# A change to a kernel

A Trainium2 kernel in raw Bass. Each change is traced through the code before it is run; then its result is given, and at the end why.

## The inputs

From the reference program:

~~~python
kernel_name = 'mk_perceiver_d1_seqx_r4_75c85e'
~~~

The reference program's inputs, by name, type and shape:

~~~text
x: float32 [2, 64, 256]
ctx_1024: float32 [2, 1024, 256]
L0_xattn_Wq: float32 [256, 256]
L0_xattn_Wk: float32 [256, 256]
L0_xattn_Wv: float32 [256, 256]
L0_xattn_gru_wih: float32 [768, 256]
L0_xattn_gru_whh: float32 [768, 256]
L0_xattn_gru_bih: float32 [768]
L0_xattn_gru_bhh: float32 [768]
L0_xattn_slot_norm_w: float32 [256]
L0_xattn_input_norm_w: float32 [256]
L0_ffn_Wg: float32 [256, 8]
L0_ffn_bg: float32 [8]
L0_ffn_W1: float32 [8, 256, 1024]
L0_ffn_b1: float32 [8, 1024]
L0_ffn_W2: float32 [8, 1024, 256]
L0_ffn_b2: float32 [8, 256]
L0_ffn_gamma: float32 [256]
L0_ffn_beta: float32 [256]
~~~

## The kernel

This version passes the check below. Parts that the changes do not touch are left out, as marked.

~~~python
from contextlib import ExitStack
import concourse.bass as bass
from concourse import mybir
F32 = mybir.dt.float32
I32 = mybir.dt.int32
U32 = mybir.dt.uint32
ALU = mybir.AluOpType
ACT = mybir.ActivationFunctionType
AX_X = mybir.AxisListType.X
P = 128
RSQRT_SEED = 1597463007.0
PI = 3.1415927410125732
class Steps:
    def __init__(self, sem):
        self.sem, self.base, self.local, self.turn, self.per_turn = sem, 0, 0, None, 0
# ... lines 16 to 24 left out
        self.base, self.local, self.turn, self.per_turn = self.base + self.local, 0, turn, per_turn
    def leave(self, turns):
        assert self.local == self.per_turn, (self.local, self.per_turn)
        self.base, self.local, self.turn = self.base + turns * self.per_turn, 0, None
def perceiver_layer(nc, x, ctx, attn_w, gru_w, expert_w, cols, rows, b2, out):
    B, M, D = ctx.shape
    T = x.shape[0]
    K = T // B
    C = D // P
    E = expert_w.shape[0]
    MT = M // P
    FC = (expert_w.shape[2] // (2 * C)) // P
    FF = FC * P
    G = 3 * C
    TURNS = 3
    HEADS = 16
    DK = D // HEADS
    RMS_EPS, SUM_EPS, LN_EPS, GATE_EPS = 1e-6, 1e-6, 1e-5, 1e-8
    SCALE = float(D) ** -0.5
    assert T == P and B == 2 and C == 2
    W_SLOT, W_IN = 0, C
    B_IH = 2 * C
    B_HH = B_IH + G
    B1 = B_HH + G
    WG = B1 + E * FC
    NCOLS = WG + C * E
    R_IN, R_BG, R_GAMMA, R_BETA = 0, D, D + E, 2 * D + E
    NROWS = 3 * D + E
    assert cols.shape[1] == NCOLS and rows.shape[1] == NROWS
    with ExitStack() as stack:
        def sb(name, shape, dt=F32):
# ... lines 56 to 62 stand in the diff
                n = 1
                for k in shape[1:]:
                    n *= k
                assert at[0] + n <= area.shape[1]
                view = area[:, at[0]:at[0] + n]
                at[0] += n
                if len(shape) == 3:
                    view = view.rearrange("p (a b) -> p a b", a=shape[1])
# ... lines 71 to 77 stand in the diff
        w_qk = sb("w_qk", [P, C, D])
        w_vi = sb("w_vi", [P, C, G * P])
        colv = sb("colv", [P, NCOLS])
        rowv = sb("rowv", [P, NROWS])
        b2s = sb("b2s", [E, D])
        xs = sb("xs", [P, D])
        xn = sb("xn", [P, D])
        ident = sb("ident", [P, P])
        ones = sb("ones", [P, P])
# ... lines 87 to 107 stand in the diff
        ms_v = sb("ms_v", [P, MT])
        ms_y = sb("ms_y", [P, MT])
        ms_a = sb("ms_a", [P, MT])
        r_ctx = sb("r_ctx", [P, B, MT])
        st6 = sb("st6", [P, 6])
        mv = sb("mv", [P, 2])
        s_v = sb("s_v", [P, 1])
# ... lines 115 to 121 stand in the diff
        ang = later([P, P])
        mixw = later([P, P])
        row_sum = sb("row_sum", [P, 1])
        row_inv = sb("row_inv", [P, 1])
        x2 = later([P, D])
        xf_t = later([P, C, T])
        gl = later([P, E])
        g8 = later([P, 8])
        gneg = later([P, 1])
        gsum = later([P, 1])
        ginv = later([P, 1])
        gtop = later([P, 8])
        gix = sb("gix", [P, 8], U32)
        gixf = later([P, 8])
        iota = sb("iota", [P, E])
        pick = later([P, 2, E])
        cw = later([P, E])
        cw_t = sb("cw_t", [E, P])
        h_t = later([P, 4, T])
        acc = later([P, D])
        fin = later([P, D])
        x_in, cols_in, rows_in, b2_in = sem("x_in"), sem("cols_in"), sem("rows_in"), sem("b2_in")
        aw_in, gw_in = sem("aw_in"), sem("gw_in")
        ctx_in = [sem(f"ctx_in{b}") for b in range(B)]
        expert_in = [sem(f"expert_in{e}") for e in range(E)]
        out_done = sem("out_done")
        pool_step, consts_ready = sem("pool_step"), sem("consts_ready")
        vec_step = sem("vec_step")
        ln_ready = sem("ln_ready")
        ctx_sq = sem("ctx_sq")
        r_ready = sem("r_ready")
        ctx_n_act, ctx_n_vec = sem("ctx_n_act"), sem("ctx_n_vec")
        pair_t = sem("pair_t")
        pair_act, pair_vec = sem("pair_act"), sem("pair_vec")
# ... lines 156 to 177 stand in the diff
            sem("ang_ready"), sem("sin_ready"), sem("sin2_ready"), sem("mix_exp"), sem("mix_ready"))
        mixed = sem("mixed")
        xf_ready = sem("xf_ready")
        gate_raw, gate_ready, gate_exp, cw_ready, cw_turned, cw_t_ready, bias2 = (
            sem("gate_raw"), sem("gate_ready"), sem("gate_exp"), sem("cw_ready"), sem("cw_turned"),
            sem("cw_t_ready"), sem("bias2"))
# ... lines 184 to 201 stand in the diff
        def pair_act_count(j):
            return j // 2 + 1
        def pair_vec_count(j):
            return (j + 1) // 2
        block = stack.enter_context(nc.Block())
        @block.sync
# ... lines 208 to 217 stand in the diff
                sp.dma_start(w1w2[:, e, :], expert_w[e]).then_inc(expert_in[e], 16)
            sp.wait_ge(fin_ready, 1)
            sp.dma_start(out[:, :], fin[:, :]).then_inc(out_done, 16)
            sp.wait_ge(out_done, 16)
        @block.gpsimd
        def _(pool):
            def diagonal(m, base):
                return pool.affine_select(out=m[:, :], in_=m[:, :], compare_op=ALU.not_equal, fill=1.0,
                                          base=base, pattern=[[-1, P]], channel_multiplier=1)
            pool.memset(ident[:, :], 0.0).then_inc(pool_step, 1)
# ... lines 228 to 245 stand in the diff
                act.wait_ge(ctx_in[b], 16)
                for t in range(1, MT, 2):
                    last = act.activation(squares_at(b, t), context_tile(b, t), ACT.Square,
                                          accum_out=ms[:, b, t:t + 1])
# ... lines 250 to 274 stand in the diff
            act.activation(mixw[:, :], mixw[:, :], ACT.Exp).then_inc(mix_exp, 1)
            act.wait_ge(gate_ready, 1)
            act.activation(gl[:, :], gl[:, :], ACT.Exp, bias=gneg[:, 0:1], accum_out=gsum[:, 0:1])\
               .then_inc(gate_exp, 1)
            for n in range(E * FC):
                act.wait_ge(hidden, n + 1)
                if n >= 4:
                    act.wait_ge(down_done, n - 3)
                act.activation(h_t[:, n % 4, :], bank[n % 4][:, 0:T], ACT.Gelu,
# ... lines 284 to 293 stand in the diff
                for c in range(C):
                    last = pe.matmul(bank[7][:, i * D:(i + 1) * D], aw[:, 0, c, i * P:(i + 1) * P],
                                     aw[:, 1, c, :], start=(c == 0), stop=(c == C - 1))
            last.then_inc(w_qk_done, 1)
            def turn_pair(j):
                b, t = divmod(2 * j, MT)
                pe.wait_ge(ctx_n_vec, b * MT // 2 + t // 2 + 1)
                pe.wait_ge(ctx_n_act, b * MT // 2 + t // 2 + 1)
                if j >= 3:
                    if (j - 3) % 2:
                        pe.wait_ge(pair_vec, pair_vec_count(j - 3))
                    else:
                        pe.wait_ge(pair_act, pair_act_count(j - 3))
                for c in range(C):
                    for k in range(2):
                        o = (2 * c + k) * P
                        last = pe.transpose(bank[pair_banks[j % 3]][:, o:o + P],
                                            ctx_n[:, b, t + k, c * P:(c + 1) * P], ident[:, :])
                last.then_inc(pair_t, 1)
            for j in range(PAIRS // 2):
# ... lines 314 to 321 stand in the diff
            last.then_inc(w_vi_done, 1)
            for j in range(PAIRS // 2, PAIRS):
                turn_pair(j)
# ... lines 325 to 385 stand in the diff
            pe.wait_ge(consts_ready, CONSTS)
            pe.wait_ge(red_ready, 1)
            pe.matmul(bank[7][0:DK, 0:P], red[:, :], same_slot[:, :], start=True, stop=True).then_inc(m_raw, 1)
            pe.wait_ge(m_ready, 1)
            pe.matmul(bank[7][:, P:2 * P], m_t[:, :], m_t[:, :], start=True, stop=True).then_inc(ang_raw, 1)
            pe.wait_ge(mix_ready, 1)
            pe.matmul(bank[6][:, 0:D], mixw[:, :], xn[:, :], start=True, stop=True).then_inc(mixed, 1)
            pe.wait_ge(ln_ready, 3)
            for c in range(C):
                last = pe.transpose(bank[7][:, c * T:(c + 1) * T], xn[:, c * P:(c + 1) * P], ident[:, :])
            last.then_inc(x_t, 1)
            pe.wait_ge(xf_ready, 1)
            for c in range(C):
                last = pe.matmul(bank[6][:, 0:E], xf_t[:, c, :], colv[:, WG + c * E:WG + (c + 1) * E],
                                 start=(c == 0), stop=(c == C - 1))
            last.then_inc(gate_raw, 1)
            def up(n):
                e, f = divmod(n, FC)
                if f == 0:
                    pe.wait_ge(expert_in[e], 16)
                if n >= 4:
                    pe.wait_ge(gelu_done, n - 3)
                for c in range(C):
                    last = pe.matmul(bank[n % 4][:, 0:T], w1w2[:, e, c * FF + f * P:c * FF + (f + 1) * P],
                                     xf_t[:, c, :], start=(c == 0), stop=(c == C - 1))
                last.then_inc(hidden, 1)
            def down(n):
                e, f = divmod(n, FC)
# ... lines 414 to 416 left out
                o = C * FF + f * D
                last = pe.matmul(bank[4 + e % 2][:, 0:D], h_t[:, n % 4, :], w1w2[:, e, o:o + D],
                                 start=(f == 0), stop=(f == FC - 1))
                last.then_inc(down_done, 1)
            LAG = 2
            for n in range(E * FC + LAG):
# ... lines 423 to 426 left out
                if n == 6:
                    pe.wait_ge(cw_ready, 1)
                    pe.transpose(bank[7][0:E, 256:256 + P], cw[:, :], ident[:, :]).then_inc(cw_turned, 1)
                if n == 8:
                    pe.wait_ge(cw_t_ready, 1)
                    pe.wait_ge(b2_in, 16)
                    pe.matmul(bank[6][:, 256:256 + D], cw_t[:, :], b2s[:, :], start=True, stop=True)\
                      .then_inc(bias2, 1)
        @block.vector
        def _(dve):
            steps = Steps(vec_step)
            def step(instruction):
                dve.wait_ge(vec_step, steps.count(steps.after(instruction)))
            def rsqrt(mean, scale, eps, v, y, a, result):
                step(dve.tensor_scalar(v, mean, scale, eps, ALU.mult, ALU.add))
                step(dve.tensor_scalar(y.bitcast(I32), v.bitcast(I32), -0.5, RSQRT_SEED, ALU.mult, ALU.add))
                for last in (False, False, True):
                    step(dve.tensor_tensor(a, y, y, ALU.mult))
                    step(dve.scalar_tensor_tensor(out=a, in0=a, scalar=-0.5, in1=v, op0=ALU.mult, op1=ALU.mult))
                    step(dve.scalar_tensor_tensor(out=result if last else y, in0=a, scalar=1.5, in1=y,
                                                  op0=ALU.add, op1=ALU.mult))
            def layernorm_stats(src):
                step(dve.bn_stats(st6[:, :], src))
                step(dve.bn_aggr(mv[:, :], st6[:, :]))
                rsqrt(mv[:, 1:2], 1.0, LN_EPS, s_v[:, :], s_y[:, :], s_a[:, :], rstd[:, :])
            def layernorm(dst, src):
                layernorm_stats(src)
                return dve.tensor_scalar(dst, src, mv[:, 0:1], rstd[:, 0:1], ALU.subtract, ALU.mult)
# ... lines 455 to 466 stand in the diff
                    last = dve.tensor_tensor_reduce(squares_at(b, t), context_tile(b, t), context_tile(b, t), 1.0, 0.0,
                                                    ALU.mult, ALU.add, ms[:, b, t:t + 1])
                step(last)
                dve.wait_ge(ctx_sq, b + 1)
                rsqrt(ms[:, b, :], 1.0 / D, RMS_EPS, ms_v[:, :], ms_y[:, :], ms_a[:, :], ms_a[:, :])
# ... lines 472 to 478 stand in the diff
                    dve.wait_ge(rows_in, 16)
                    for i in range(C):
                        last = dve.scalar_tensor_tensor(
                            out=w_qk[:, i, :], in0=bank[7][:, i * D:(i + 1) * D],
                            scalar=colv[:, W_SLOT + i:W_SLOT + i + 1], in1=rowv[:, R_IN:R_IN + D],
                            op0=ALU.mult, op1=ALU.mult)
# ... lines 485 to 563 stand in the diff
            step(layernorm(xn[:, :], x1[:, :]))
            dve.tensor_reduce(red[:, :], xn[:, :].rearrange("p (h k) -> p k h", h=HEADS), AX_X, ALU.add)\
               .then_inc(red_ready, 1)
            dve.wait_ge(m_raw, 1)
            dve.tensor_scalar(m_t[:, :], bank[7][0:DK, 0:P], 1.0 / (B * HEADS), None, ALU.mult).then_inc(m_ready, 1)
            dve.wait_ge(ang_raw, 1)
            dve.tensor_scalar(ang[:, :], bank[7][:, P:2 * P], PI, -PI, ALU.min, ALU.max).then_inc(ang_ready, 1)
            dve.wait_ge(sin_ready, 1)
            dve.tensor_tensor(mixw[:, :], ang[:, :], ang[:, :], ALU.mult).then_inc(sin2_ready, 1)
            dve.wait_ge(consts_ready, CONSTS)
            dve.wait_ge(mix_exp, 1)
            dve.tensor_tensor_reduce(mixw[:, :], mixw[:, :], same_batch[:, :], 1.0, 0.0, ALU.mult, ALU.add,
                                     row_sum[:, :]).then_inc(mix_ready, 1)
            dve.wait_ge(mix_ready, 1)
            step(dve.reciprocal(row_inv[:, :], row_sum[:, :]))
            dve.wait_ge(mixed, 1)
            step(dve.scalar_tensor_tensor(out=x2[:, :], in0=bank[6][:, 0:D], scalar=row_inv[:, 0:1],
                                          in1=x1[:, :], op0=ALU.mult, op1=ALU.add))
            layernorm(xn[:, :], x2[:, :]).then_inc(ln_ready, 2)
            dve.wait_ge(x_t, 2)
            dve.tensor_copy(xf_t[:, :, :], bank[7][:, 0:C * T].rearrange("p (c k) -> p c k", c=C))\
               .then_inc(xf_ready, 1)
            dve.wait_ge(gate_raw, 1)
            step(dve.tensor_tensor(gl[:, :], bank[6][:, 0:E], rowv[:, R_BG:R_BG + E], ALU.add))
            dve.tensor_reduce(gneg[:, :], gl[:, :], AX_X, ALU.max, negate=True).then_inc(gate_ready, 1)
            dve.wait_ge(gate_exp, 1)
            step(dve.reciprocal(ginv[:, :], gsum[:, :]))
            step(dve.tensor_scalar(gl[:, :], gl[:, :], ginv[:, 0:1], None, ALU.mult))
            step(dve.max(g8[:, :], gl[:, :]))
            step(dve.max_index(gix[:, :], g8[:, :], gl[:, :]))
            step(dve.tensor_copy(gixf[:, :], gix[:, :]))
            step(dve.tensor_scalar(gtop[:, 0:1], g8[:, 0:1], g8[:, 1:2], GATE_EPS, ALU.add, ALU.add))
            step(dve.reciprocal(gtop[:, 1:2], gtop[:, 0:1]))
            step(dve.tensor_scalar(gtop[:, 2:4], g8[:, 0:2], gtop[:, 1:2], None, ALU.mult))
            for i in range(2):
                step(dve.tensor_scalar(pick[:, i, :], iota[:, :], gixf[:, i:i + 1], gtop[:, 2 + i:3 + i],
                                       ALU.is_equal, ALU.mult))
            dve.tensor_tensor(cw[:, :], pick[:, 0, :], pick[:, 1, :], ALU.add).then_inc(cw_ready, 1)
            dve.wait_ge(cw_turned, 1)
            dve.tensor_copy(cw_t[:, :], bank[7][0:E, 256:256 + P]).then_inc(cw_t_ready, 1)
            dve.wait_ge(bias2, 1)
            step(dve.tensor_copy(acc[:, :], bank[6][:, 256:256 + D]))
            dve.wait_ge(cw_ready, 1)
            for e in range(E):
                dve.wait_ge(down_done, FC * (e + 1))
                dve.scalar_tensor_tensor(out=acc[:, :], in0=bank[4 + e % 2][:, 0:D], scalar=cw[:, e:e + 1],
                                         in1=acc[:, :], op0=ALU.mult, op1=ALU.add).then_inc(y_folded, 1)
                dve.wait_ge(y_folded, e + 1)
            step(layernorm(acc[:, :], acc[:, :]))
# ... lines 613 to 619 stand in the diff
    from concourse.bass_utils import run_bass_kernel_spmd
    a = {k: np.asarray(v) for k, v in inputs.items()}
    B, K, D = a["x"].shape
    C = D // P
    E = a["L0_ffn_Wg"].shape[1]
    FF = a["L0_ffn_W1"].shape[2]
    def chunked(w):
        return w.reshape(-1, P, w.shape[-1]).transpose(1, 0, 2)
    def column(v):
        return v.reshape(-1, P).T
    x = a["x"].reshape(B * K, D)
    attn_w = np.stack([chunked(a[f"L0_xattn_W{n}"]) for n in "qkv"], axis=1)
    gru_w = np.stack([chunked(a[f"L0_xattn_gru_w{n}h"].T) for n in "ih"], axis=1)
    w1 = a["L0_ffn_W1"].reshape(E, C, P, FF).transpose(0, 2, 1, 3).reshape(E, P, C * FF)
    w2 = a["L0_ffn_W2"].reshape(E, FF // P, P, D).transpose(0, 2, 1, 3).reshape(E, P, C * FF)
    expert_w = np.concatenate([w1, w2], axis=2)
    cols = np.concatenate(
        [column(a["L0_xattn_slot_norm_w"]), column(a["L0_xattn_input_norm_w"]), column(a["L0_xattn_gru_bih"]),
         column(a["L0_xattn_gru_bhh"]), column(a["L0_ffn_b1"].reshape(-1)),
         chunked(a["L0_ffn_Wg"]).reshape(P, C * E)], axis=1)
    rows = np.concatenate([a["L0_xattn_input_norm_w"], a["L0_ffn_bg"], a["L0_ffn_gamma"], a["L0_ffn_beta"]])[None]
    arrays = {"in_x": x, "in_ctx": a["ctx_1024"], "in_attn_w": attn_w, "in_gru_w": gru_w,
              "in_expert_w": expert_w, "in_cols": cols, "in_rows": rows, "in_b2": a["L0_ffn_b2"]}
    arrays = {k: np.ascontiguousarray(v) for k, v in arrays.items()}
    nc = bacc.Bacc("TRN2", target_bir_lowering=False, num_devices=1)
    args = [nc.dram_tensor(n, v.shape, mybir.dt.from_np(v.dtype), kind="ExternalInput").ap()
            for n, v in arrays.items()]
# ... lines 647 to 649 left out
    return r.results[0]["out"].reshape(B, K, D)
~~~

## The check

Each version is built for the chip and then run in the instruction-level simulator with its race detector on. The run must end, and the outputs must be finite and agree with the reference within bounds. A version can fail by a data race, a semaphore race, a deadlock, NaN or inf, wrong values, a read of memory that it has not written, or a refusal by the build. The simulator fills memory that was never written with NaN and refuses most reads of bytes that still belong to an earlier tile. The race detector takes semaphore waits and drains, with what follows from them, as order. Queue order serves between TensorE's matmuls and transposes, except in the row-tile case below; on another engine it does not order a compute instruction's write after an earlier compute instruction's read, whatever the distance. It also counts as data races, when nothing orders them, two engines on one PSUM bank and 32-partition quadrant, reads included; two matmuls from different row tiles of one tiling mode into one bank and quadrant; and two Pool instructions in which different Q7 cores both read or both write the same 16 partitions, the cores being counted from each operand's start partition. A wait on an engine's compute instruction covers its earlier compute instructions. Most reads of SBUF or PSUM bytes last written under another tensor's name are refused, padding included.

## Change 1, to the kernel above

~~~diff
--- before.py
+++ after.py
@@ -56,7 +56,15 @@
             return stack.enter_context(nc.sbuf_tensor(name, shape, dt))
         def sem(name):
             return stack.enter_context(nc.semaphore(name))
-        bank = [stack.enter_context(nc.psum_tensor(f"bank{i}", [P, 512], F32)) for i in range(8)]
+        bank = [None] * 8
+        scores_ps = stack.enter_context(nc.psum_tensor("scores_ps", [P, B, MT, T], F32))
+        gates_ps = stack.enter_context(nc.psum_tensor("gates_ps", [P, 4 * C, T], F32))
+        for i in range(4):
+            bank[i] = scores_ps[:, i // 2, (i % 2) * MT // 2:(i % 2 + 1) * MT // 2, :].rearrange("p t k -> p (t k)")
+        for i in range(2):
+            bank[4 + i] = gates_ps[:, i * 2 * C:(i + 1) * 2 * C, :].rearrange("p g k -> p (g k)")
+        for i in (6, 7):
+            bank[i] = stack.enter_context(nc.psum_tensor(f"bank{i}", [P, 512], F32))[:, :]
         def inside(area):
             at = [0]
             def place(shape):
@@ -71,7 +79,7 @@
                 return view
             return place
         w1w2 = sb("w1w2", [P, E, 2 * C * FF])
-        ctx_n = sb("ctx_n", [P, B, MT, D])
+        ctx_n = sb("ctx_n", [P, B, MT, D + 1])
         ctx_t = sb("ctx_t", [P, C, B * M])
         aw = sb("aw", [P, 3, C, D])
         gw = sb("gw", [P, 2, C, G * P])
@@ -87,21 +95,24 @@
         same_batch = sb("same_batch", [P, P])
         same_slot = sb("same_slot", [P, P])
         slots = sb("slots", [P, C, T])
-        sq = [sb(f"sq{b}", [P, C, K]) for b in range(B)]
-        q_t = [sb(f"q_t{b}", [P, C, K]) for b in range(B)]
-        attn = [sb(f"attn{b}", [P, MT, K]) for b in range(B)]
-        mx = [sb(f"mx{b}", [P, MT]) for b in range(B)]
-        den = [sb(f"den{b}", [P, MT]) for b in range(B)]
-        u_t = [sb(f"u_t{b}", [P, C, K]) for b in range(B)]
-        rs_v = [sb(f"rs_v{b}", [P, K]) for b in range(B)]
-        rs_y = [sb(f"rs_y{b}", [P, K]) for b in range(B)]
-        rs_a = [sb(f"rs_a{b}", [P, K]) for b in range(B)]
-        gru_tile = inside(aw[:, :, :, :].rearrange("p w c d -> p (w c d)"))
-        rz = [gru_tile([P, 2 * C, K]) for b in range(B)]
-        hh = [gru_tile([P, C, K]) for b in range(B)]
-        hq = [gru_tile([P, C, K]) for b in range(B)]
-        nn = [gru_tile([P, C, K]) for b in range(B)]
-        n2 = [gru_tile([P, C, K]) for b in range(B)]
+        attn = sb("attn", [P, B, MT, K])
+        mx = sb("mx", [P, B, MT])
+        den = sb("den", [P, B, MT])
+        loop_tile = inside(aw[:, :, :, :].rearrange("p w c d -> p (w c d)"))
+        sq = loop_tile([P, C, T])
+        q_t = loop_tile([P, C, T])
+        rz = loop_tile([P, 2 * C, T])
+        hh = loop_tile([P, C, T])
+        hq = loop_tile([P, C, T])
+        nn = sb("nn", [P, C, T])
+        zh = sb("zh", [P, C, T])
+        u_n = sb("u_n", [P, D])
+        u_t = sb("u_t", [P, C, T])
+        rs_v = sb("rs_v", [P, T])
+        rs_y = sb("rs_y", [P, T])
+        rs_a = sb("rs_a", [P, T])
+        c_v = sb("c_v", [P, 1])
+        c_inv = sb("c_inv", [P, 1])
         b_rz = sb("b_rz", [P, 2 * C])
         b_hn = sb("b_hn", [P, C])
         ms = sb("ms", [P, B, MT])
@@ -115,7 +126,7 @@
         s_y = sb("s_y", [P, 1])
         s_a = sb("s_a", [P, 1])
         rstd = sb("rstd", [P, 1])
-        later = inside(ctx_n[:, :, :, :].rearrange("p b t d -> p (b t d)"))
+        later = inside(ctx_t[:, :, :].rearrange("p c m -> p (c m)"))
         x1 = later([P, D])
         red = later([P, DK])
         m_t = sb("m_t", [DK, P])
@@ -156,22 +167,24 @@
         x_t = sem("x_t")
         w_qk_done, w_vi_done = sem("w_qk_done"), sem("w_vi_done")
         w_out = sem("w_out")
-        slots_ready = [sem(f"slots_ready{b}") for b in range(B)]
-        sq_ready = [sem(f"sq_ready{b}") for b in range(B)]
-        q_raw = [sem(f"q_raw{b}") for b in range(B)]
-        gh_ready = [sem(f"gh_ready{b}") for b in range(B)]
-        q_ready = [sem(f"q_ready{b}") for b in range(B)]
-        scores_ready = [sem(f"scores_ready{b}") for b in range(B)]
-        shifted = [sem(f"shifted{b}") for b in range(B)]
-        exp_ready = [sem(f"exp_ready{b}") for b in range(B)]
-        attn_ready = [sem(f"attn_ready{b}") for b in range(B)]
-        u_raw = [sem(f"u_raw{b}") for b in range(B)]
-        u_ready = [sem(f"u_ready{b}") for b in range(B)]
-        gx_ready = [sem(f"gx_ready{b}") for b in range(B)]
-        rz_pre = [sem(f"rz_pre{b}") for b in range(B)]
-        rz_ready = [sem(f"rz_ready{b}") for b in range(B)]
-        n_pre = [sem(f"n_pre{b}") for b in range(B)]
-        n_ready = [sem(f"n_ready{b}") for b in range(B)]
+        slots_ready = sem("slots_ready")
+        sq_ready = sem("sq_ready")
+        q_raw = sem("q_raw")
+        gh_ready = sem("gh_ready")
+        q_ready = sem("q_ready")
+        scores_ready = sem("scores_ready")
+        shifted = sem("shifted")
+        exp_ready = sem("exp_ready")
+        attn_ready = sem("attn_ready")
+        u_raw = sem("u_raw")
+        u_n_ready = sem("u_n_ready")
+        u_turned = sem("u_turned")
+        u_ready = sem("u_ready")
+        gx_ready = sem("gx_ready")
+        r_gate = sem("r_gate")
+        z_gate = sem("z_gate")
+        n_pre = sem("n_pre")
+        n_ready = sem("n_ready")
         slots_back = sem("slots_back")
         red_ready, m_raw, m_ready, ang_raw = sem("red_ready"), sem("m_raw"), sem("m_ready"), sem("ang_raw")
         ang_ready, sin_ready, sin2_ready, mix_exp, mix_ready = (
@@ -184,18 +197,19 @@
         hidden, gelu_done, down_done, y_ready, y_folded = (
             sem("hidden"), sem("gelu_done"), sem("down_done"), sem("y_ready"), sem("y_folded"))
         fin_ready = sem("fin_ready")
-        scores = [bank[b][:, :].rearrange("p (t k) -> p t k", t=MT) for b in range(B)]
-        gates = [bank[2 + b][:, :].rearrange("p (g k) -> p g k", k=K) for b in range(B)]
-        misc = [bank[4 + b] for b in range(B)]
-        q_ps = [misc[b][:, 0:C * K].rearrange("p (c k) -> p c k", c=C) for b in range(B)]
-        ssq_ps = [misc[b][:, C * K:(C + 1) * K] for b in range(B)]
-        u_ps = [misc[b][:, (C + 1) * K:(2 * C + 1) * K].rearrange("p (c k) -> p c k", c=C) for b in range(B)]
-        sum_ps = [misc[b][:, (2 * C + 1) * K:(2 * C + 2) * K] for b in range(B)]
-        pair_banks = [0, 1, 6]
+        q_ps = bank[6][:, 0:C * T].rearrange("p (c k) -> p c k", c=C)
+        ssq_ps = bank[6][:, C * T:(C + 1) * T]
+        u_ps = bank[7][:, 0:D + 1]
+        GROUPS = 4
+        GT = B * MT // GROUPS
+        def group(tile, g):
+            b, half = divmod(g, GROUPS // B)
+            return tile[:, b, half * GT:(half + 1) * GT]
+        pair_banks = [0, 1, 2]
         PAIRS = B * MT // 2
         HN, XN = 2 * C, 3 * C
         def context_tile(b, t):
-            return ctx_n[:, b, t, :].rearrange("p (c m) -> p c m", c=C)
+            return ctx_n[:, b, t, 0:D].rearrange("p (c m) -> p c m", c=C)
         def squares_at(b, t):
             o = (b * MT + t) * P
             return ctx_t[:, :, o:o + P]
@@ -208,10 +222,10 @@
         def _(sp):
             sp.dma_start(xs[:, :], x[:, :]).then_inc(x_in, 16)
             sp.dma_start(colv[:, :], cols[:, :]).then_inc(cols_in, 16)
-            sp.dma_start(ctx_n[:, 0, :, :], ctx[0].rearrange("(p t) d -> p t d", t=MT)).then_inc(ctx_in[0], 16)
+            sp.dma_start(ctx_n[:, 0, :, 0:D], ctx[0].rearrange("(p t) d -> p t d", t=MT)).then_inc(ctx_in[0], 16)
             sp.dma_start(aw[:, :, :, :], attn_w[:, :, :, :]).then_inc(aw_in, 16)
             sp.dma_start(rowv[:, :], rows.to_broadcast([P, NROWS])).then_inc(rows_in, 16)
-            sp.dma_start(ctx_n[:, 1, :, :], ctx[1].rearrange("(p t) d -> p t d", t=MT)).then_inc(ctx_in[1], 16)
+            sp.dma_start(ctx_n[:, 1, :, 0:D], ctx[1].rearrange("(p t) d -> p t d", t=MT)).then_inc(ctx_in[1], 16)
             sp.dma_start(gw[:, :, :, :], gru_w[:, :, :, :]).then_inc(gw_in, 16)
             sp.dma_start(b2s[:, :], b2[:, :]).then_inc(b2_in, 16)
             for e in range(E):
@@ -228,18 +242,19 @@
             pool.wait_ge(pool_step, 1)
             diagonal(ident, 0).then_inc(consts_ready, 1)
             pool.memset(ones[:, :], 1.0).then_inc(consts_ready, 1)
+            pool.memset(ctx_n[:, :, :, D:D + 1], 1.0).then_inc(consts_ready, 1)
             pool.memset(same_batch[:, :], 0.0).then_inc(pool_step, 1)
             pool.memset(same_slot[:, :], 0.0).then_inc(pool_step, 1)
             pool.wait_ge(pool_step, 3)
             for b in range(B):
                 pool.memset(same_batch[b * K:(b + 1) * K, b * K:(b + 1) * K], 1.0).then_inc(consts_ready, 1)
-            pool.wait_ge(consts_ready, 2 + B)
+            pool.wait_ge(consts_ready, 3 + B)
             for i, base in enumerate((0, K, -K)):
                 diagonal(same_slot, base).then_inc(pool_step, 1)
                 pool.wait_ge(pool_step, 4 + i)
             pool.iota(iota[:, :], pattern=[[1, E]], base=0, channel_multiplier=0,
                       allow_small_or_imprecise_dtypes=True).then_inc(consts_ready, 1)
-        CONSTS = 2 + B + 1
+        CONSTS = 3 + B + 1
         @block.scalar
         def _(act):
             for b in range(B):
@@ -250,25 +265,28 @@
                 last.then_inc(ctx_sq, 1)
                 act.wait_ge(r_ready, b + 1)
                 for t in range(1, MT, 2):
-                    act.activation(ctx_n[:, b, t, :], ctx_n[:, b, t, :], ACT.Copy,
+                    act.activation(ctx_n[:, b, t, 0:D], ctx_n[:, b, t, 0:D], ACT.Copy,
                                    scale=r_ctx[:, b, t:t + 1]).then_inc(ctx_n_act, 1)
                 for j in range(b * MT // 2, (b + 1) * MT // 2, 2):
                     act.wait_ge(pair_t, j + 1)
-                    src = bank[pair_banks[j % 3]][:, :].rearrange("p (c m) -> p c m", c=C)
+                    src = bank[pair_banks[j % 3]].rearrange("p (c m) -> p c m", c=C)
                     act.activation(ctx_t[:, :, j * 2 * P:(j + 1) * 2 * P], src, ACT.Copy).then_inc(pair_act, 1)
             with act.Fori(0, TURNS) as turn:
-                for b in range(B):
-                    act.wait_ge(slots_ready[b], turn + 1)
-                    act.activation(sq[b][:, :, :], slots[:, :, b * K:(b + 1) * K], ACT.Square)\
-                       .then_inc(sq_ready[b], 1)
-                for b in range(B):
-                    act.wait_ge(shifted[b], turn + 1)
-                    act.activation(attn[b][:, :, :], attn[b][:, :, :], ACT.Exp).then_inc(exp_ready[b], 1)
-                for b in range(B):
-                    act.wait_ge(rz_pre[b], turn + 1)
-                    act.activation(rz[b][:, :, :], rz[b][:, :, :], ACT.Tanh, scale=0.5).then_inc(rz_ready[b], 1)
-                    act.wait_ge(n_pre[b], turn + 1)
-                    act.activation(nn[b][:, :, :], nn[b][:, :, :], ACT.Tanh).then_inc(n_ready[b], 1)
+                act.wait_ge(slots_ready, turn + 1)
+                act.activation(sq[:, :, :], slots[:, :, :], ACT.Square).then_inc(sq_ready, 1)
+                for g in range(GROUPS):
+                    act.wait_ge(shifted, turn * GROUPS + (g + 1))
+                    act.activation(group(attn, g), group(attn, g), ACT.Exp).then_inc(exp_ready, 1)
+                act.wait_ge(gx_ready, turn * 3 + 1)
+                for g in range(C):
+                    last = act.activation(rz[:, g, :], gates_ps[:, g, :], ACT.Tanh, scale=0.5, bias=b_rz[:, g:g + 1])
+                last.then_inc(r_gate, 1)
+                act.wait_ge(gx_ready, turn * 3 + 3)
+                for g in range(C, 2 * C):
+                    last = act.activation(rz[:, g, :], gates_ps[:, g, :], ACT.Tanh, scale=0.5, bias=b_rz[:, g:g + 1])
+                last.then_inc(z_gate, 1)
+                act.wait_ge(n_pre, turn + 1)
+                act.activation(nn[:, :, :], nn[:, :, :], ACT.Tanh).then_inc(n_ready, 1)
             act.wait_ge(ang_ready, 1)
             act.activation(ang[:, :], ang[:, :], ACT.Sin, scale=0.5).then_inc(sin_ready, 1)
             act.wait_ge(sin2_ready, 1)
@@ -284,10 +302,10 @@
                                bias=colv[:, B1 + n:B1 + n + 1]).then_inc(gelu_done, 1)
         @block.tensor
         def _(pe):
-            pe.wait_ge(consts_ready, 2)
+            pe.wait_ge(consts_ready, 3)
             pe.wait_ge(ln_ready, 1)
             for c in range(C):
-                last = pe.transpose(bank[4][:, c * T:(c + 1) * T], xn[:, c * P:(c + 1) * P], ident[:, :])
+                last = pe.transpose(bank[6][:, c * T:(c + 1) * T], xn[:, c * P:(c + 1) * P], ident[:, :])
             last.then_inc(x_t, 1)
             pe.wait_ge(aw_in, 16)
             for i in range(C):
@@ -314,8 +332,8 @@
                 turn_pair(j)
             pe.wait_ge(gw_in, 16)
             for i in range(C):
-                for dst, g0, g1 in ((bank[2 + i][:, :], 0, 2 * C * P),
-                                    (bank[5][:, i * C * P:(i + 1) * C * P], 2 * C * P, G * P)):
+                for dst, g0, g1 in ((bank[4 + i], 0, 2 * C * P),
+                                    (bank[3][:, i * C * P:(i + 1) * C * P], 2 * C * P, G * P)):
                     for c in range(C):
                         last = pe.matmul(dst, aw[:, 2, c, i * P:(i + 1) * P], gw[:, 0, c, g0:g1],
                                          start=(c == 0), stop=(c == C - 1))
@@ -325,61 +343,53 @@
             pe.wait_ge(w_out, 2)
             pe.wait_ge(pair_act, PAIRS // 2)
             pe.wait_ge(pair_vec, PAIRS // 2)
-            def query(b, turn):
-                pe.wait_ge(slots_ready[b], turn + 1)
+            with pe.Fori(0, TURNS) as turn:
+                pe.wait_ge(slots_ready, turn + 1)
                 for i in range(C):
                     for c in range(C):
-                        pe.matmul(q_ps[b][:, i, :], w_qk[:, c, i * P:(i + 1) * P],
-                                  slots[:, c, b * K:(b + 1) * K], start=(c == 0), stop=(c == C - 1))
-                pe.wait_ge(sq_ready[b], turn + 1)
+                        pe.matmul(q_ps[:, i, :], w_qk[:, c, i * P:(i + 1) * P], slots[:, c, :],
+                                  start=(c == 0), stop=(c == C - 1))
+                pe.wait_ge(sq_ready, turn + 1)
                 for c in range(C):
-                    last = pe.matmul(ssq_ps[b], ones[:, :], sq[b][:, c, :], start=(c == 0), stop=(c == C - 1))
-                last.then_inc(q_raw[b], 1)
-            def hidden_gates(b):
+                    last = pe.matmul(ssq_ps, ones[:, :], sq[:, c, :], start=(c == 0), stop=(c == C - 1))
+                last.then_inc(q_raw, 1)
                 for g in range(G):
                     for c in range(C):
-                        last = pe.matmul(gates[b][:, g, :], gw[:, 1, c, g * P:(g + 1) * P],
-                                         slots[:, c, b * K:(b + 1) * K],
-                                         start=(g == 0 and c == 0), stop=False, skip_group_check=True)
-                last.then_inc(gh_ready[b], 1)
-            def score(b, turn):
-                pe.wait_ge(q_ready[b], turn + 1)
-                for t in range(MT):
-                    for c in range(C):
-                        o = (b * MT + t) * P
-                        last = pe.matmul(scores[b][:, t, :], ctx_t[:, c, o:o + P], q_t[b][:, c, :],
-                                         start=(c == 0), stop=(c == C - 1))
-                last.then_inc(scores_ready[b], 1)
-            def update(b, turn):
-                pe.wait_ge(attn_ready[b], turn + 1)
-                for t in range(MT):
-                    pe.matmul(sum_ps[b], ones[:, :], attn[b][:, t, :], start=(t == 0), stop=(t == MT - 1))
-                for i in range(C):
-                    for t in range(MT):
-                        last = pe.matmul(u_ps[b][:, i, :], ctx_n[:, b, t, i * P:(i + 1) * P],
-                                         attn[b][:, t, :], start=(t == 0), stop=(t == MT - 1))
-                last.then_inc(u_raw[b], 1)
-            def input_gates(b, turn):
-                pe.wait_ge(u_ready[b], turn + 1)
-                for g in range(G):
-                    dst = g if g < 2 * C else XN + g - 2 * C
-                    for c in range(C):
-                        last = pe.matmul(gates[b][:, dst, :], w_vi[:, c, g * P:(g + 1) * P], u_t[b][:, c, :],
-                                         start=False, stop=(g == G - 1 and c == C - 1), skip_group_check=True)
-                last.then_inc(gx_ready[b], 1)
-            with pe.Fori(0, TURNS) as turn:
-                query(0, turn)
-                hidden_gates(0)
-                score(0, turn)
-                query(1, turn)
-                hidden_gates(1)
-                score(1, turn)
-                update(0, turn)
-                input_gates(0, turn)
-                update(1, turn)
-                input_gates(1, turn)
-            for b in range(B):
-                pe.wait_ge(slots_ready[b], TURNS + 1)
+                        last = pe.matmul(gates_ps[:, g, :], gw[:, 1, c, g * P:(g + 1) * P], slots[:, c, :],
+                                         start=(g in (0, 2 * C) and c == 0), stop=False, skip_group_check=True)
+                last.then_inc(gh_ready, 1)
+                pe.wait_ge(q_ready, turn + 1)
+                for g in range(GROUPS):
+                    for k in range(GT):
+                        b, t = divmod(g * GT + k, MT)
+                        for c in range(C):
+                            o = (b * MT + t) * P
+                            last = pe.matmul(scores_ps[:, b, t, :], ctx_t[:, c, o:o + P], q_t[:, c, :],
+                                             start=(c == 0), stop=(c == C - 1))
+                    last.then_inc(scores_ready, 1)
+                for g in range(GROUPS):
+                    pe.wait_ge(attn_ready, turn * GROUPS + (g + 1))
+                    for k in range(GT):
+                        b, t = divmod(g * GT + k, MT)
+                        last = pe.matmul(u_ps[b * K:(b + 1) * K, :], attn[:, b, t, :], ctx_n[:, b, t, :],
+                                         start=(t == 0), stop=(t == MT - 1))
+                last.then_inc(u_raw, 1)
+                pe.wait_ge(u_n_ready, turn + 1)
+                for c in range(C):
+                    last = pe.transpose(q_ps[:, c, :], u_n[:, c * P:(c + 1) * P], ident[:, :])
+                last.then_inc(u_turned, 1)
+                pe.wait_ge(u_ready, turn + 1)
+                for gate in (0, 2, 1):
+                    if gate == 1:
+                        pe.wait_ge(r_gate, turn + 1)
+                    for i in range(C):
+                        g = gate * C + i
+                        dst = XN + i if gate == 2 else g
+                        for c in range(C):
+                            last = pe.matmul(gates_ps[:, dst, :], w_vi[:, c, g * P:(g + 1) * P], u_t[:, c, :],
+                                             start=False, stop=(c == C - 1), skip_group_check=True)
+                    last.then_inc(gx_ready, 1)
+            pe.wait_ge(slots_ready, TURNS + 1)
             for c in range(C):
                 last = pe.transpose(bank[6][:, c * P:(c + 1) * P], slots[:, c, :], ident[:, :])
             last.then_inc(slots_back, 1)
@@ -455,12 +465,11 @@
             dve.wait_ge(x_in, 16)
             layernorm(xn[:, :], xs[:, :]).then_inc(ln_ready, 1)
             dve.wait_ge(cols_in, 16)
-            dve.tensor_tensor(b_rz[:, :], colv[:, B_IH:B_IH + 2 * C], colv[:, B_HH:B_HH + 2 * C], ALU.add)
+            step(dve.tensor_tensor(b_rz[:, :], colv[:, B_IH:B_IH + 2 * C], colv[:, B_HH:B_HH + 2 * C], ALU.add))
+            dve.tensor_scalar(b_rz[:, :], b_rz[:, :], 0.5, None, ALU.mult)
             dve.tensor_scalar(b_hn[:, :], colv[:, B_HH + 2 * C:B_HH + G], 0.5, None, ALU.mult)
             dve.wait_ge(x_t, 1)
-            for b in range(B):
-                src = bank[4][:, 0:C * T].rearrange("p (c k) -> p c k", c=C)[:, :, b * K:(b + 1) * K]
-                dve.tensor_copy(slots[:, :, b * K:(b + 1) * K], src).then_inc(slots_ready[b], 1)
+            dve.tensor_copy(slots[:, :, :], q_ps).then_inc(slots_ready, 1)
             for b in range(B):
                 dve.wait_ge(ctx_in[b], 16)
                 for t in range(0, MT, 2):
@@ -472,7 +481,7 @@
                 dve.tensor_copy(r_ctx[:, b, :], ms_a[:, :]).then_inc(r_ready, 1)
                 dve.wait_ge(r_ready, b + 1)
                 for t in range(0, MT, 2):
-                    dve.tensor_scalar(ctx_n[:, b, t, :], ctx_n[:, b, t, :], r_ctx[:, b, t:t + 1], None,
+                    dve.tensor_scalar(ctx_n[:, b, t, 0:D], ctx_n[:, b, t, 0:D], r_ctx[:, b, t:t + 1], None,
                                       ALU.mult).then_inc(ctx_n_vec, 1)
                 if b == 0:
                     dve.wait_ge(w_qk_done, 1)
@@ -485,79 +494,66 @@
                     last.then_inc(w_out, 1)
                 for j in range(b * MT // 2 + 1, (b + 1) * MT // 2, 2):
                     dve.wait_ge(pair_t, j + 1)
-                    src = bank[pair_banks[j % 3]][:, :].rearrange("p (c m) -> p c m", c=C)
+                    src = bank[pair_banks[j % 3]].rearrange("p (c m) -> p c m", c=C)
                     dve.tensor_copy(ctx_t[:, :, j * 2 * P:(j + 1) * 2 * P], src).then_inc(pair_vec, 1)
                 if b == 0:
                     dve.wait_ge(w_vi_done, 1)
                     for i in range(C):
                         w_in = colv[:, W_IN + i:W_IN + i + 1]
-                        dve.tensor_scalar(w_vi[:, i, 0:2 * C * P], bank[2 + i][:, :], w_in, None, ALU.mult)
-                        last = dve.tensor_scalar(w_vi[:, i, 2 * C * P:G * P], bank[5][:, i * C * P:(i + 1) * C * P],
+                        dve.tensor_scalar(w_vi[:, i, 0:2 * C * P], bank[4 + i], w_in, None, ALU.mult)
+                        last = dve.tensor_scalar(w_vi[:, i, 2 * C * P:G * P], bank[3][:, i * C * P:(i + 1) * C * P],
                                                  w_in, None, ALU.mult)
                     last.then_inc(w_out, 1)
-            def per_chunk(col, n):
-                return col.unsqueeze(2).to_broadcast([P, n, K])
-            def per_token(tile):
-                return tile.unsqueeze(1).to_broadcast([P, C, K])
-            def scale_query(b, turn):
-                dve.wait_ge(q_raw[b], turn + 1)
-                rsqrt(ssq_ps[b], 1.0 / D, RMS_EPS, rs_v[b][:, :], rs_y[b][:, :], rs_a[b][:, :], rs_a[b][:, :])
-                dve.scalar_tensor_tensor(out=q_t[b][:, :, :], in0=q_ps[b], scalar=SCALE,
-                                         in1=per_token(rs_a[b][:, :]), op0=ALU.mult, op1=ALU.mult)\
-                   .then_inc(q_ready[b], 1)
-            def shift_scores(b, turn):
-                dve.wait_ge(scores_ready[b], turn + 1)
-                step(dve.tensor_reduce(mx[b][:, :], scores[b], AX_X, ALU.max))
-                dve.tensor_tensor(attn[b][:, :, :], scores[b], mx[b][:, :].unsqueeze(2).to_broadcast([P, MT, K]),
-                                  ALU.subtract).then_inc(shifted[b], 1)
-            def normalise(b, turn):
-                dve.wait_ge(exp_ready[b], turn + 1)
-                step(dve.tensor_reduce(den[b][:, :], attn[b][:, :, :], AX_X, ALU.add))
-                step(dve.reciprocal(den[b][:, :], den[b][:, :]))
-                dve.tensor_tensor(attn[b][:, :, :], attn[b][:, :, :],
-                                  den[b][:, :].unsqueeze(2).to_broadcast([P, MT, K]), ALU.mult)\
-                   .then_inc(attn_ready[b], 1)
-            def hidden_n(b, turn):
-                dve.wait_ge(gh_ready[b], turn + 1)
-                step(dve.scalar_tensor_tensor(out=hh[b][:, :, :], in0=gates[b][:, HN:HN + C, :], scalar=0.5,
-                                              in1=per_chunk(b_hn[:, :], C), op0=ALU.mult, op1=ALU.add))
-                step(dve.tensor_tensor(hq[b][:, :, :], hh[b][:, :, :],
-                                       per_chunk(colv[:, B_IH + 2 * C:B_IH + G], C), ALU.add))
-            def scale_update(b, turn):
-                dve.wait_ge(u_raw[b], turn + 1)
-                step(dve.tensor_scalar(rs_v[b][:, :], sum_ps[b], SUM_EPS, None, ALU.add))
-                step(dve.reciprocal(rs_y[b][:, :], rs_v[b][:, :]))
-                dve.tensor_tensor(u_t[b][:, :, :], u_ps[b], per_token(rs_y[b][:, :]), ALU.mult)\
-                   .then_inc(u_ready[b], 1)
-            def gate(b, turn):
-                dve.wait_ge(gx_ready[b], turn + 1)
-                dve.tensor_tensor(rz[b][:, :, :], gates[b][:, 0:2 * C, :], per_chunk(b_rz[:, :], 2 * C), ALU.add)\
-                   .then_inc(rz_pre[b], 1)
-                step(dve.tensor_tensor(nn[b][:, :, :], gates[b][:, XN:XN + C, :], hq[b][:, :, :], ALU.add))
-                dve.wait_ge(rz_ready[b], turn + 1)
-                step(dve.tensor_tensor(n2[b][:, :, :], rz[b][:, 0:C, :], hh[b][:, :, :], ALU.mult))
-                dve.tensor_tensor(nn[b][:, :, :], nn[b][:, :, :], n2[b][:, :, :], ALU.add).then_inc(n_pre[b], 1)
-                mine = slots[:, :, b * K:(b + 1) * K]
-                dve.wait_ge(n_ready[b], turn + 1)
-                step(dve.tensor_tensor(n2[b][:, :, :], mine, nn[b][:, :, :], ALU.subtract))
-                step(dve.scalar_tensor_tensor(out=n2[b][:, :, :], in0=rz[b][:, C:2 * C, :], scalar=1.0,
-                                              in1=n2[b][:, :, :], op0=ALU.add, op1=ALU.mult))
-                dve.scalar_tensor_tensor(out=mine, in0=n2[b][:, :, :], scalar=0.5, in1=nn[b][:, :, :],
-                                         op0=ALU.mult, op1=ALU.add).then_inc(slots_ready[b], 1)
+            def per_chunk(col):
+                return col.unsqueeze(2).to_broadcast([P, C, T])
+            def per_slot(tile):
+                return tile.unsqueeze(2).to_broadcast([P, GT, K])
+            def shift_scores(g, turn):
+                b = g * GT // MT
+                mine = group(scores_ps, g)[:, :, b * K:(b + 1) * K]
+                dve.wait_ge(scores_ready, turn * GROUPS + (g + 1))
+                step(dve.tensor_reduce(group(mx, g), mine, AX_X, ALU.max))
+                dve.tensor_tensor(group(attn, g), mine, per_slot(group(mx, g)), ALU.subtract).then_inc(shifted, 1)
+            def normalise(g, turn):
+                dve.wait_ge(exp_ready, turn * GROUPS + (g + 1))
+                step(dve.tensor_reduce(group(den, g), group(attn, g), AX_X, ALU.add))
+                step(dve.reciprocal(group(den, g), group(den, g)))
+                dve.tensor_tensor(group(attn, g), group(attn, g), per_slot(group(den, g)), ALU.mult)\
+                   .then_inc(attn_ready, 1)
             with dve.Fori(0, TURNS) as turn:
                 steps.enter(turn, STEPS_PER_TURN)
-                scale_query(0, turn)
-                scale_query(1, turn)
-                shift_scores(0, turn)
-                hidden_n(0, turn)
-                normalise(0, turn)
-                shift_scores(1, turn)
-                hidden_n(1, turn)
-                normalise(1, turn)
-                scale_update(0, turn)
-                gate(0, turn)
-                scale_update(1, turn)
-                gate(1, turn)
+                dve.wait_ge(q_raw, turn + 1)
+                rsqrt(ssq_ps, 1.0 / D, RMS_EPS, rs_v[:, :], rs_y[:, :], rs_a[:, :], rs_a[:, :])
+                dve.scalar_tensor_tensor(out=q_t[:, :, :], in0=q_ps, scalar=SCALE,
+                                         in1=rs_a[:, :].unsqueeze(1).to_broadcast([P, C, T]),
+                                         op0=ALU.mult, op1=ALU.mult).then_inc(q_ready, 1)
+                dve.wait_ge(gh_ready, turn + 1)
+                step(dve.scalar_tensor_tensor(out=hh[:, :, :], in0=gates_ps[:, HN:HN + C, :], scalar=0.5,
+                                              in1=per_chunk(b_hn[:, :]), op0=ALU.mult, op1=ALU.add))
+                step(dve.tensor_tensor(hq[:, :, :], hh[:, :, :], per_chunk(colv[:, B_IH + 2 * C:B_IH + G]), ALU.add))
+                for g in range(GROUPS):
+                    shift_scores(g, turn)
+                    if g >= 1:
+                        normalise(g - 1, turn)
+                normalise(GROUPS - 1, turn)
+                dve.wait_ge(u_raw, turn + 1)
+                step(dve.tensor_scalar(c_v[:, :], u_ps[:, D:D + 1], SUM_EPS, None, ALU.add))
+                step(dve.reciprocal(c_inv[:, :], c_v[:, :]))
+                dve.tensor_scalar(u_n[:, :], u_ps[:, 0:D], c_inv[:, 0:1], None, ALU.mult).then_inc(u_n_ready, 1)
+                dve.wait_ge(u_turned, turn + 1)
+                dve.tensor_copy(u_t[:, :, :], q_ps).then_inc(u_ready, 1)
+                dve.wait_ge(r_gate, turn + 1)
+                step(dve.tensor_tensor(zh[:, :, :], rz[:, 0:C, :], hh[:, :, :], ALU.mult))
+                step(dve.tensor_tensor(hq[:, :, :], hq[:, :, :], zh[:, :, :], ALU.add))
+                dve.wait_ge(gx_ready, turn * 3 + 2)
+                dve.tensor_tensor(nn[:, :, :], gates_ps[:, XN:XN + C, :], hq[:, :, :], ALU.add).then_inc(n_pre, 1)
+                dve.wait_ge(z_gate, turn + 1)
+                step(dve.tensor_scalar(hh[:, :, :], rz[:, C:2 * C, :], 0.5, 0.5, ALU.mult, ALU.add))
+                step(dve.tensor_tensor(zh[:, :, :], hh[:, :, :], slots[:, :, :], ALU.mult))
+                step(dve.tensor_scalar(hh[:, :, :], hh[:, :, :], -1.0, 1.0, ALU.mult, ALU.add))
+                dve.wait_ge(n_ready, turn + 1)
+                step(dve.tensor_tensor(nn[:, :, :], nn[:, :, :], hh[:, :, :], ALU.mult))
+                dve.tensor_tensor(slots[:, :, :], nn[:, :, :], zh[:, :, :], ALU.add).then_inc(slots_ready, 1)
             steps.leave(TURNS)
             dve.wait_ge(slots_back, 1)
             step(dve.tensor_tensor(x1[:, :], bank[6][:, 0:D], xs[:, :], ALU.add))
@@ -613,7 +609,7 @@
             step(dve.tensor_tensor(acc[:, :], acc[:, :], rowv[:, R_GAMMA:R_GAMMA + D], ALU.mult))
             step(dve.tensor_tensor(x2[:, :], x2[:, :], rowv[:, R_BETA:R_BETA + D], ALU.add))
             dve.tensor_tensor(fin[:, :], acc[:, :], x2[:, :], ALU.add).then_inc(fin_ready, 1)
-STEPS_PER_TURN = 44
+STEPS_PER_TURN = 33
 def kernel(**inputs):
     import numpy as np
     import concourse.bacc as bacc
~~~

### Trace

**Step 1, the hunks.**
- PSUM: `scores_ps` [P,B,MT,T], `gates_ps` [P,4C,T]; `bank[0..5]` become views, `bank[6]` and `bank[7]` become APs.
- `ctx_n` gains a column D.
- Per-batch tiles merge; `sq,q_t,rz,hh,hq` live in `aw`; `nn,zh,u_n,u_t,rs_*,c_v,c_inv` are their own tensors.
- `later` moves from `ctx_n` to `ctx_t`.
- Semaphores per batch become single; new `u_n_ready,u_turned,r_gate,z_gate`.
- `q_ps,ssq_ps` in bank 6, `u_ps` in bank 7; four groups; pair banks [0,1,2].
- DMAs write `ctx_n[...,0:D]`; Pool memsets column D; CONSTS 6.
- ACT, PE and DVE loops are rewritten; setup banks are moved (x transpose to 6, w_vi to 4, 5, 3); b_rz is halved; STEPS_PER_TURN 33.

**Step 2, sizes.** With D=256, C=2, T=128, K=64 and M=1024 (from `ctx_1024`), MT=8. `scores_ps` is 2·8·128·4 = 8192 B, four banks. `gates_ps` is 4096 B, two banks. With 6 and 7 that makes eight. View i=1 is `[:,0,4:8,:]`, i=3 is `[:,1,4:8,:]`: 512 floats each. PSUM fits. `loop_tile` takes 256+256+512+256+256 = 1536, and `aw` has 3·2·256 = 1536, so `assert at[0] + n <= area.shape[1]` holds with nothing left over. `later` needs roughly 2100 floats out of 4096. SBUF growth is small: about 1 KiB. The total depends on E and FF. If they were 8 and 1024, the sum is 163904 (w1w2, ctx_n, ctx_t) + 18432 (aw, gw) + 8192 (w_qk, w_vi) + 4512 (colv, rowv, b2s) + 4096 + 1024 + 4096 + 4096 + 1536 + 1024 and below 1 KiB of small tiles, near 211.8 kB against about 212,800 B. It fits.

**Step 3, Pool constants.** Can a later increment stand in for the memset of column D in PE's `wait_ge(consts_ready, 3)`? Increments 1 to 3 are ident, ones, column D. The fourth comes after `pool.wait_ge(pool_step, 3)`, met only by the zero memsets issued after all three, so it covers them. Then `3 + B` = 5, and iota makes 6 = CONSTS. The memset bytes (offset 256 of each 257-float row) are disjoint from the DMA's and from the scaling writes, all cut to `0:D`. PE's wait orders it before the first read of `ctx_n[:, b, t, :]`.

**Step 4, setup banks.** The x transposes write bank 6; DVE copies `q_ps` to slots and increments `slots_ready` to 1; PE's next bank 6 write waits for that. Pairs: j=3 reuses bank 0 after waiting for pair 0's copy, j=5 bank 2 after pair 2. Banks 4, 5, 3 receive w_vi; DVE reads after `w_vi_done`; the loop starts after `w_out` 2, `pair_act` 4 and `pair_vec` 4. In bank 3 the second group's start clears bits only, and the first group is finished. No two engines meet on a bank here.

**Step 5, aliasing in `aw`.** ACT writes `sq` on turn 0 after `slots_ready` 1, an early count. Is PE done with `aw`? ACT's last setup wait is `pair_t` 7, from pair 6, which PE issues after the w_vi matmuls. A wait on a compute instruction covers earlier compute instructions of that engine, so the last `aw` reads are complete. DVE's `q_t` and `hh` follow `w_vi_done`. `later` overlays `ctx_t`, whose last readers are score matmuls; `x1` is written after `slots_back`.

**Step 6, query and scores.** Turn 0: PE waits 1, writes `q_ps`; after `sq_ready` 1, `ssq_ps`; `q_raw`. PE then writes banks 4 and 5 for hidden gates while DVE reads bank 6: distinct. DVE gives `q_ready`. Scores of group g are exactly bank g: g=1 is b=0, t=4..7. DVE reads bank g after `turn*4+g+1` (1..4, then 5..8, last 9..12) while PE is in g+1 or later. DVE's HN read in bank 5 meets only score writes to 0..3. Slice `b*K:(b+1)*K` selects the batch's own slots, so softmax over K stays right. Next turn's writes follow `slots_ready`, after those reads.

**Step 7, softmax and update.** DVE subtract increments `shifted`, ACT exps the group in place, normalise waits `exp_ready`. Both mx and den are stepped before use. PE consumes by `attn_ready`. The matmul is lhsT [128,64], rhs [128,257], output partitions 0..63 or 64..127: 257 ≤ 512, legal column tile start 64, one row tile. The start at t=0 clears only its own quadrants, as the Trainium skill's PSUM page says, so b=1's start leaves b=0 alone. Column 256 is the sum of attn. DVE reads bank 7 after `u_raw` and PE rewrites it a turn later. `u_n` rows are slots, so `c_inv[:,0:1]` is the right scalar. Transposes into bank 6 come after `q_ready`, hence after DVE's reads; `u_turned` guards the copy.

**Step 8, gate bits.** The two starts are g=0 (bank 4) and g=4 (bank 5). The second clears bits for XN (6, 7) too; gate 2's c=0 matmul finds them clear and overwrites, c=1 adds. g=1,2,3,5 likewise overwrite, and r and z input parts then add. On turn 1 the starts clear anew. Values hold.

**Step 9, gate bank conflicts.** After `gx_ready` 1, ACT reads r in bank 4 while PE writes gate 2 in bank 5. Gate 1 goes back to bank 4: does it collide with ACT? `pe.wait_ge(r_gate, turn + 1)` stands before it. DVE reads XN in bank 5 after count 2 (5, 8 later) while PE is in bank 4; ACT reads z after 3 (6, 9). No deadlock: r_gate needs only gx_ready 1. DVE waits z_gate before publishing slots, so the next hidden matmuls follow ACT's bank 4 reads.

**Step 10, DVE same-engine order.** Stepped: rsqrt 11, hh/hq 2, groups 4·3 = 12, c_v/c_inv 2, zh/hq 2, hh/zh/hh 3, nn 1: 33, matching. Unstepped ones are `q_t`, subtract, attn multiply, `u_n`, `u_t`, the XN add and the slots add. Each is consumed through its semaphore, and their SBUF read operands (`rs_a`, mx, den, `c_inv`, hq, zh, nn, attn) are overwritten only after later waits. `slots` is written after the zh read was stepped, after `gh_ready` and `q_raw` for PE and ACT. `u_t` next turn: z_gate implied `gx_ready` 3. `b_rz` halving is unstepped, but ACT's `slots_ready` wait covers it, and the add before it is stepped.

**Step 11, arithmetic.** tanh(0.5x+0.5b) matches the halved b_rz. hq + tr·hh equals b_in + r·(hn+b_hn). z·h + (1−z)·n is the GRU result. Every DVE instruction has at most one PSUM tensor input.

**Step 12, after the loop.** PE waits `slots_ready` 4 = 1+3. Banks 6, 7 and 0..5 are all drained by then, and no removed name remains in printed use.

**Step 13, weighing.** No fault was found. The riskiest new access is gate 1's write into bank 4 beside ACT's read of r, closed by `pe.wait_ge(r_gate, turn + 1)`. The remaining doubt is the builder's handling of a multi-bank PSUM tensor and partial indexing. The forecast is a pass.

Verdict before the run: it passes the check (chance of passing: 85 in 100).

### Result

The version passed the check.

## Why change 1 passed

A near version failed with a data race:

~~~text
RaceCondition: Single-core race (core 0)
READ(ctx_n) without proper synchronization with prior op WRITE(ctx_n) which is Pool instruction #9, but this READ is only synchronized with Pool instructions through #8.
Prior Instruction I-79 :  PL Memset out=[dt.float32@ctx_n_set+256:[[4112, 128], [257, 16]]] mode=Const constant=1065353216  update:S[consts_ready]++1
Current Instruction I-507 :  PE Matmult wait:S[attn_ready]>=R[PE_tmp_504] out=[dt.float32@bank7_set:[[512, 64], [1, 257]]] in=[dt.float32@ctx_n_set:[[4112, 128], [1, 257]], dt.float32@attn_set:[[1024, 128], [1, 64]]] start_tensor_calc=True stop_tensor_calc=False tile_size=(128, 64) tile_position=(0, 0) 
~~~

From that version to this one:

~~~diff
--- before.py
+++ after.py
@@ -303,5 +303,5 @@
         @block.tensor
         def _(pe):
-            pe.wait_ge(consts_ready, 2)
+            pe.wait_ge(consts_ready, 3)
             pe.wait_ge(ln_ready, 1)
             for c in range(C):
@@ -381,4 +381,6 @@
                 pe.wait_ge(u_ready, turn + 1)
                 for gate in (0, 2, 1):
+                    if gate == 1:
+                        pe.wait_ge(r_gate, turn + 1)
                     for i in range(C):
                         g = gate * C + i
~~~

The change adds a Pool-written operand to the update matmul: column `D` of `ctx_n`, filled by `pool.memset(ctx_n[:, :, :, D:D + 1], 1.0)`. PE's only wait on Pool before the loop is `pe.wait_ge(consts_ready, 3)`; `CONSTS` is awaited after it. The first three increments come from ident, ones and this memset. The fourth is issued only behind `pool.wait_ge(pool_step, 3)`, which covers all three, so no later one can stand in.

The near version waits for 2. Its message says the matmul on `[1, 257]` of `ctx_n` is synchronized only through Pool instruction #8, while the column memset is #9. `attn_ready` does not help: nothing printed on its path through DVE and ACT waits for that memset. The rule, from the check and the message, is that the read needs a semaphore path from the write.

The near version also lacks `pe.wait_ge(r_gate, turn + 1)`. Without it gate 1's matmuls into bank 4 could meet ACT's r reads there, a likely bank conflict that the message does not name; not run alone. The PSUM page makes such a meeting a hardware error. On a chip the early Pool memset would probably finish long before the read, but nothing would guarantee it.

The trace in hindsight. The forecast was right. Step 3 decided the place that the near run exposes: it counted increments 1 to 3 and tied `wait_ge(consts_ready, 3)` to column `D`. Step 9 closed the other differing line, although step 13 ranked that one as the riskiest and not the one the message names. Recounted: 11 + 2 + 12 + 2 + 2 + 3 + 1 = 33, and 1536 floats in `aw`. The byte sum in step 2 rests on assumed values, "If they were 8 and 1024"; the pass settles that the build finds space. It also settles the doubt about the multi-bank PSUM tensors and their partial indexing in the builder.

To carry over. When a matmul operand is widened by a column that another engine fills, recount the consumer's wait on that engine's semaphore so that it includes the new fill, and check that no later increment can meet the count first.
